# A change to a kernel

A Trainium2 kernel in raw Bass. Each change is traced through the code before it is run; then its result is given, and at the end why.

## The inputs

From the reference program:

~~~python
kernel_name = 'mk_gps_d1_gnn_r32_a1e355'
~~~

The reference program's inputs, by name, type and shape:

~~~text
x: float32 [3125, 256]
src: int32 [50000]
dst: int32 [50000]
edge_weight: float32 [50000]
L0_gnn_W: float32 [512, 256]
L0_gnn_b: float32 [256]
L0_mix_w_qkv: float32 [768, 256, 5]
L0_mix_bn_gamma: float32 [768]
L0_mix_bn_beta: float32 [768]
L0_mix_w_dw: float32 [768, 1, 5]
L0_mix_w_pw: float32 [768, 32, 1]
L0_mix_w_res: float32 [256, 512, 1]
L0_mix_b_res: float32 [256]
L0_ffn_Wr: float32 [256, 8]
L0_ffn_br: float32 [8]
L0_ffn_ln_g: float32 [8, 256]
L0_ffn_ln_b: float32 [8, 256]
L0_ffn_W1: float32 [8, 256, 1024]
L0_ffn_b1: float32 [8, 1024]
L0_ffn_W2: float32 [8, 1024, 256]
L0_ffn_b2: float32 [8, 256]
~~~

## The kernel

This version passes the check below. Parts that the changes do not touch are left out, as marked.

~~~python
from contextlib import ExitStack
import numpy as np
import concourse.bass as bass
from concourse import mybir
ALU = mybir.AluOpType
ACT = mybir.ActivationFunctionType
AX = mybir.AxisListType.X
F32 = mybir.dt.float32
# ... lines 9 to 14 stand in the diff
NT = N // T
EC = E // T
KC = 20
# ... lines 18 to 24 stand in the diff
EB = (EC * T + NT * 127) // 128
BQ = 104
assert EB <= 4 * BQ
SPARE = 4 * BQ * EG
MID = float(KG * GE // 2)
Q3 = 768
OC = Q3 // 128
NG = 16
TC = 500
NE, H = 8, 1024
TB = (2 * N + NE * 127) // 128
ZG = NE + 2
ZW = C + ZG
LA = [0, 3, 6, 9, 12, 13]
LN_ = 3
WIDE = 12
# ... lines 41 to 45 left out
AHEAD = 10
# ... lines 47 to 57 left out
MAXNORM = float(np.float32(1.0 - 1e-5))
REACH = float(np.arctanh(np.float64(MAXNORM)))
MIN_NORM = 1e-15
ATT_EPS = 1e-15
GR = 15
def need(eng, sem, count):
    if isinstance(count, int) and count <= 0:
        return
    eng.wait_ge(sem, count)
def over(eng, count, ring, body, ahead=0, peel=1):
    last = (count - ahead) // ring
    for t in range(min(peel * ring, count)):
        body(t, t % ring, t // ring)
    if last > peel:
        with eng.Fori(peel, last) as i:
            for s in range(ring):
# ... lines 74 to 79 stand in the diff
    with ExitStack() as ctx:
        def sb(name, shape, dt=F32):
            return ctx.enter_context(nc.sbuf_tensor(name, shape, dt))
        def sem(name):
            return ctx.enter_context(nc.semaphore(name))
        A = sb("arena_a", [128, OC * N])
        CC = sb("arena_c", [128, NT * C + 2 * N + GR * C])
        D = sb("arena_d", [128, 4 * H])
        ED = sb("arena_e", [128, 4 * H])
        X = sb("x", [128, NT, C])
        node = sb("node", [128, 4 * C])
        junk = [node[0:T, C * s:C * s + C] for s in range(2)]
        squares = node[0:T, 0:Q3]
        gnn2 = node[:, :].rearrange("p (k c) -> p k c", k=2)
        small = sb("small", [128, 1680])
        bn = sb("bn", [128, 50 * OC])
        def cutter(area):
            at = [0]
            def cut(n, dt=F32):
                a = area[:, at[0]:at[0] + n]
                at[0] += n
                return a if dt == F32 else a.bitcast(dt)
            return cut
        HC = A[:, :].rearrange("p (j n) -> p j n", j=OC)
# ... lines 104 to 106 left out
        S = CC[:, 0:2 * N]
        HT = S.rearrange("p (k n) -> p k n", k=2)
# ... lines 109 to 111 left out
        cut = cutter(small)
        iota, ident, tri, ones = [cut(128) for _ in range(4)]
# ... lines 114 to 129 left out
        prod = A[0:T, 0:NT * EC // 2].bitcast(F16).rearrange("p (t c k) -> p t c k", t=NT, c=KC)
        cut = cutter(A[:, NT * EC // 2:])
        same = cut((KC - 1) * EC // 2, BF16)[0:T, :].rearrange("p (s n) -> p s n", s=KC - 1)
        tile_c = cut(EC // 2, BF16)[0:T, :]
        pc = cut(EC)[0:T, :]
        e_q = cut(EC // 2, BF16)[0:T, :]
        member = A[0:T, NT * EC:NT * EC + NT * EC // 2].bitcast(BF16).rearrange("p (t c k) -> p t c k", t=NT, c=KC)
        cut = cutter(A)
        hotq = [cut(NQ * KC // 2, BF16)[0:T, :].rearrange("p (a q c) -> p a q c", q=NQ, c=2) for _ in range(2)]
        hotf = [cut(NF * NQ * KC // 2, BF16)[0:T, :].rearrange("p (a n c) -> p a n c", n=NF * NQ, c=2) for _ in range(2)]
        cut = cutter(A[:, 15000:])
        src_i, dst_i = [cut(EC, I32)[0:T, :] for _ in range(2)]
        w_e, src_f, tile_f, e1 = [cut(EC)[0:T, :] for _ in range(4)]
        zero = S[:, 3750:3750 + SPARE // BQ * GE * NF // 2]
        cut = cutter(A[:, 15000:])
# ... lines 145 to 147 left out
        cut = cutter(ED)
        field = cut(NF * EC // 2, BF16)[0:T, :].rearrange("p (f c) -> p f c", f=NF)
        iota_c = cut(128 * 4 // 2, BF16)[0:T, :].rearrange("p (n c) -> p n c", c=4)
        staged = cut(NK * GE * NF // 2)
        ebase = staged[0:T, 0:NT * NK // 2].bitcast(F16)
        stage = staged.bitcast(BF16).rearrange("p (k n) -> p k n", k=NK)
        didx = cut(NK, I32)
        keep_on = cut((NK - 1) * NT // 2 + 1, BF16)[:, 0:(NK - 1) * NT].rearrange("p (k t) -> p k t", t=NT)
        carry = [cut(GE * NF // 2, BF16)[0:NT, :] for _ in range(2)]
        gfirst_t = cut(NK)[0:NT, :]
        tile_row = ED[:, 4096 - BQ:4096].bitcast(I32)
        place_hot = A[0:NT, 10000:10000 + NK * 64].bitcast(BF16).rearrange("p (k n) -> p k n", k=NK)
        cut = cutter(ED)
        recs_raw = cut(4 * 128 * NF // 2, BF16)[0:BQ, :].rearrange("p (q e f) -> p q e f", q=4, f=NF)
        wcols = cut(4 * BQ)
        gix = cut(4 * BQ, I32)
        rowb = cut(2 * BQ, BF16)
        cut = cutter(ED)
# ... lines 166 to 174 stand in the diff
        epack = cut(1)[0:BQ, :]
        etile_i = cut(1, I32)[0:BQ, :]
        in_tile, in_chunk = [cut(NT * NK) for _ in range(2)]
        assert 2 * EC + 3 * NK * NT + 4 * NT + 6 <= 2700
        cut = cutter(R[:, GR * C - 256:])
        ident_b, tri_b, ones_b = [cut(64, BF16) for _ in range(3)]
        ident_h = cut(64, F16)
        cut = cutter(R)
        pa, pb = [cut(EC)[0:T, :] for _ in range(2)]
        e_p = bn[0:T, 40:40 + EC // 2].bitcast(BF16)
        cut = cutter(D)
        ng, gcum, gcum2, gfirst, koff, delta = [cut(NT * NK) for _ in range(6)]
        tot_b = cut(NT * NK // 2, BF16)[0:T, :]
        dest, over_, spare, keep = [cut(NK) for _ in range(4)]
        dumped = cut(NK)
        gtile, nblk, bcum = [cut(NT) for _ in range(3)]
        cut = cutter(D)
# ... lines 192 to 196 left out
        cut = cutter(D)
        oT = [cut(500).rearrange("p (k n) -> p k n", k=4) for _ in range(2)]
        osq = cut(512)[0:T, :]
        cut = cutter(bn)
# ... lines 201 to 203 left out
        cut = cutter(S)
# ... lines 205 to 209 left out
        b2f = ED[0:NE, 3660:3660 + C]
        cut = cutter(D)
        bhi, bmid, blo = [cut(C // 2, BF16)[0:NE, :] for _ in range(3)]
        zT = [cut(2 * T).rearrange("p (k n) -> p k n", k=2) for _ in range(2)]
        cut = cutter(D)
# ... lines 215 to 220 left out
        cut = cutter(D)
        gel = [cut(H) for _ in range(2)]
        W1b = [a.rearrange("p (k h) -> p k h", k=2) for a in (D[:, 2 * H:4 * H], ED[:, 0:2 * H])]
        xsb = [ED[:, 2880 + ZW * s:2880 + ZW * s + ZW] for s in range(4)]
        cut = cutter(A[:, NE * (2 * H + C // 2):])
        xeT = [cut(2 * 128).rearrange("p (k n) -> p k n", k=2) for _ in range(2)]
        ysb = [cut(C) for _ in range(2)]
        cut = cutter(ED)
# ... lines 229 to 240 left out
        cut = cutter(bn)
        fetch, home = [cut(TB, I32) for _ in range(2)]
# ... lines 243 to 247 left out
        expert_row = CC[:, NE * 8 * C:NE * 8 * C + TB].bitcast(I32)
        ps = ctx.enter_context(nc.psum_tensor("ps", [128, 8, 512], F32))
        psf = ps[:, :, :].rearrange("p b n -> p (b n)")
        def pair(b):
            return ps[0:T, 6 + b // 2 % 2, C * (b % 2):C * (b % 2) + C]
        ld_src, ld_edges, ld_w, ld_bd = sem("ld_src"), sem("ld_edges"), sem("ld_w"), sem("ld_bd")
        ld_x = [sem(f"ld_x{u}") for u in range(5)]
        ld_g = sem("ld_g")
        zeroed, bd_zeroed = sem("zeroed"), sem("bd_zeroed")
        filled = sem("filled")
        pool_c = sem("pool_c")
        dve_step, pool_step = sem("dve_step"), sem("pool_step")
        row_in = sem("row_in")
        row_out = sem("row_out")
        act_go = sem("act_go")
        mix_added, m_gb = sem("mixing_added"), sem("m_gb")
        mixed = sem("mixed")
        ft_ready, f2_ready = sem("ft_ready"), sem("f2_ready")
# ... lines 266 to 272 stand in the diff
        e_dest, e_hot, e_mm, e_stage = sem("edge_dest"), sem("edge_hot"), sem("edge_sort_mm"), sem("edge_staged")
        e_scat, e_tr, e_rec = sem("edge_scattered"), sem("edge_transposed"), sem("edge_records")
        etile_ready, tile_row_in = sem("etile_ready"), sem("tile_row_in")
        ln_ready, hb_ready = sem("ln_ready"), sem("hb_ready")
        tp_done, tp_evac = sem("tp_done"), sem("tp_evac")
        y_mm, y_ready, acc_ready, acc_init = sem("y_mm"), sem("y_ready"), sem("acc_ready"), sem("acc_init")
        y_out = [sem(f"y_stored{k}") for k in range(YB)]
        qk_mm, qk_act, qk_dve = sem("qk_mm"), sem("qk_act"), sem("qk_dve")
        bn_ready, hc_ready, bd_ready = sem("bn_ready"), sem("hc_ready"), sem("bd_ready")
        p_h, p_s, a_h, a_s, a_root = sem("mix_h"), sem("mix_s"), sem("mix_h_out"), sem("mix_s_out"), sem("mix_root")
        v_eps, a_den, v_at = sem("mix_eps"), sem("mix_den"), sem("mix_attention")
        p_tr, a_oT, a_sq, p_ft, a_out = sem("mix_tr"), sem("mix_oT"), sem("mix_sq"), sem("mix_ft"), sem("mix_out")
        recs_in = sem("recs_in")
        gix_ready = sem("gix_ready")
        gth = [sem(f"gathered{k}") for k in range(GR)]
        hot_ready, selm, g_mm, g_acc = sem("selection_hot"), sem("selection_ready"), sem("g_mm"), sem("g_acc")
# ... lines 289 to 294 left out
        l_hot, l_own, l_tile, l_mm, l_idx = sem("list_hot"), sem("list_owner"), sem("list_tile"), sem("list_mm"), sem("list_indices")
        w1_in, w2_in, b_in, b_split, b3_in = sem("w1_in"), sem("w2_in"), sem("b_in"), sem("b_split"), sem("b3_in")
        xs_in = [sem(f"xs_in{k}") for k in range(4)]
        m_xt, m_xe, m_g1, m_ge, m_g2, m_y = [sem("m_" + n) for n in ("xt", "xe", "g1", "ge", "g2", "y")]
        m_w1, dve_go = sem("m_w1"), sem("dve_go")
        gate_w = sem("gate_weights_ready")
        m_wc, m_xn = sem("m_wc"), sem("m_rows_normalised")
        added = sem("expert_added")
        block = ctx.enter_context(nc.Block())
        @block.sync
        def _(sp):
            x_t = io["x"].rearrange("(t p) c -> p t c", p=T)
            for u in range(5):
                sp.dma_start(X[0:112, 5 * u:5 * u + 5, :], x_t[0:112, 5 * u:5 * u + 5, :]).then_inc(ld_x[u], 16)
                sp.dma_start(X[112:T, 5 * u:5 * u + 5, :], x_t[112:T, 5 * u:5 * u + 5, :]).then_inc(ld_x[u], 16)
            for half in range(2):
# ... lines 311 to 317 stand in the diff
            sp.dma_start(b1T, io["b1T"]).then_inc(ld_w, 16)
            sp.dma_start(lng, io["ln_gT"].rearrange("(k p) e -> p k e", p=128)).then_inc(ld_w, 16)
            sp.dma_start(lnb, io["ln_bT"].rearrange("(k p) e -> p k e", p=128)).then_inc(ld_w, 16)
            y_t = io["y_d"].rearrange("(t p) c -> p t c", p=T)
            for t in range(NT):
                sp.wait_ge(y_ready, t + 1)
                sp.dma_start(y_t[:, t, :], ybuf[t % YB]).then_inc(y_out[t % YB], 16)
                if t == AHEAD + 4:
                    sp.wait_ge(etile_ready, 1)
                    sp.dma_start(tile_row[0:1, :], etile_i).then_inc(tile_row_in, 16)
                    sp.wait_ge(e_dest, 1)
                    sp.dma_start(wq, io["w_qT"].rearrange("(k p) c -> p k c", p=128)).then_inc(ld_w, 16)
                    sp.dma_start(dw, io["w_dw"]).then_inc(ld_w, 16)
                    sp.dma_start(gamma, io["bn_gamma"]).then_inc(ld_w, 16)
                    sp.dma_start(beta, io["bn_beta"]).then_inc(ld_w, 16)
                    sp.dma_start(wres, io["w_resT"].rearrange("(k p) c -> p k c", p=128)).then_inc(ld_w, 16)
                    sp.dma_start(bres, io["b_res"].partition_broadcast(T)).then_inc(ld_w, 16)
            sp.wait_ge(e_scat, 16 * NK)
            sp.dma_start(recs_raw.rearrange("p q e f -> p q (e f)")[:, 0:2, :],
                         io["rec_d"][0:SPARE, :].rearrange("(q p g) n -> p q (g n)", q=4, p=BQ)[:, 0:2, :]).then_inc(recs_in, 16)
# ... lines 338 to 365 left out
            sp.dma_start(z_t[112:T, :, C:ZW], gates[112:T, :, :]).then_inc(g_out, 16)
            for e in (5, 6):
                load_w2(e)
            out_t = io["out"][0:N, :].rearrange("(t p) c -> p t c", p=T)
            for u in range(5):
                t = 5 * u
                sp.dma_start(out_t[0:112, t:t + 5, :], X[0:112, t:t + 5, :]).then_inc(base_out, 16)
                sp.dma_start(out_t[112:T, t:t + 5, :], X[112:T, t:t + 5, :]).then_inc(base_out, 16)
        @block.gpsimd
        def _(pool):
            P = nc.gpsimd
            count = [0]
            def chain(ins):
                count[0] += 1
                ins.then_inc(pool_step, 1)
# ... lines 381 to 409 stand in the diff
            pool.wait_ge(e_groups, 1)
            pool.wait_ge(pool_c, 10)
            places = pcol.to_broadcast([128, NK])
            P.tensor_scalar(gcmp, gfirst_k, pcol, None, ALU.is_le)
            P.tensor_scalar(over_, gcum_k[:, :, NT - 1], pcol, None, ALU.is_le)
            chain(P.tensor_tensor(spare, spare, places, ALU.subtract))
            pool.wait_ge(e_part, 1)
            chain(P.tensor_tensor(over_[:, 0:NK - 1], over_[:, 0:NK - 1], dumped[:, 0:NK - 1], ALU.add))
            P.tensor_scalar(keep, over_, -1.0, 1.0, ALU.mult, ALU.add)
            chain(P.tensor_tensor(spare, spare, over_, ALU.mult))
            P.tensor_tensor(spare, spare, places, ALU.add)
            pool.wait_ge(e_small, 1)
            chain(P.tensor_tensor(delta_k, nblk.unsqueeze(1).to_broadcast([128, NK, NT]), step_k, ALU.subtract))
            P.tensor_copy(koff_k[:, :, 0:1], delta_k[:, :, 0:1])
            chain(P.tensor_tensor(koff_k[:, :, 1:NT], delta_k[:, :, 1:NT], delta_k[:, :, 0:NT - 1], ALU.subtract))
            chain(P.tensor_tensor(gcmp, gcmp, koff_k, ALU.mult))
            pool.sem_inc(e_offs, 1)
            for k in range(1, NK):
                P.tensor_scalar(place_hot[:, k, :], iota[0:NT, :], gfirst_t[:, k:k + 1], None, ALU.is_equal).then_inc(e_place, 1)
            pool.wait_ge(e_dest, 1)
            pool.wait_ge(filled, 16)
# ... lines 431 to 434 left out
            P.memset(bd, 0.0).then_inc(bd_zeroed, 1)
            for k in range(YB):
                pool.wait_ge(y_out[k], 16 * len(range(k, NT, YB)))
            pool.wait_ge(gix_ready, 1)
# ... lines 439 to 446 left out
            P.tensor_tensor(lg, oh1, wgt1.unsqueeze(2).to_broadcast(lift), ALU.mult)
            chain(P.tensor_tensor(cand, oh2, wgt2.unsqueeze(2).to_broadcast(lift), ALU.mult))
            P.tensor_tensor(gates[:, :, 0:NE], lg, cand, ALU.add).then_inc(g_ready, 1)
# ... lines 450 to 470 left out
        def _(pe):
            pe.wait_ge(e_mem, 1)
            for c in range(KC):
                mm = nc.tensor.matmul(ps[0:T, 0, 0:NT * NK], ident_b[0:T, 0:T], member[:, :, c, :], start=(c == 0), stop=(c == KC - 1))
            mm.then_inc(e_cnt, 1)
            pe.wait_ge(e_pairs, 1)
            for d in range(1, KC):
                lo = NK * d if d > 1 else 0
                nc.tensor.matmul(ps[0:T, 3, lo:EC], ident_b[0:T, 0:T], same[:, d - 1, lo:EC], start=(d == 1), stop=False)
# ... lines 480 to 483 left out
            def turn(t):
                pe.wait_ge(hb_ready, t + 1)
                need(pe, tp_evac, t - 1)
                for k in range(2):
                    mm = nc.tensor.transpose(ps[:, 4 - 2 * (t % 2), 128 * k:128 * k + T],
                                             hb[t % 2][:, 128 * k:128 * k + 128], ident[0:T, 0:T])
                mm.then_inc(tp_done, 1)
            def nodes(t):
# ... lines 492 to 494 left out
                for k in range(2):
                    mm = nc.tensor.matmul(ps[0:T, 5 + t % 3, :], HT[:, k, T * t:T * t + T], gnn2[:, k, :], start=(k == 0), stop=(k == 1))
                mm.then_inc(y_mm, 1)
            def tile(t):
                if t + 1 < NT:
                    turn(t + 1)
                nodes(t)
# ... lines 502 to 504 left out
            for u in range(5):
                pe.wait_ge(e_prod, u + 1)
                for t in range(5 * u, 5 * u + 5):
                    mm = nc.tensor.matmul(ps[0:T, 3, 0:EC], ident_h[0:T, 0:T], prod[:, t, :, :].rearrange("p c k -> p (c k)"),
                                          start=False, stop=(t == NT - 1))
            mm.then_inc(e_slot, 1)
            for t in range(EARLY, AHEAD):
                tile(t)
            for k in range(NK):
                pe.wait_ge(e_hot, k + 1)
                need(pe, e_stage, k - 1)
                for c in range(KC):
                    mm = nc.tensor.matmul(ps[:, k % 2, 0:NF * NQ], hotp[k % 2][:, c // 4, :, c % 4], hotf[k % 2][:, c // 2, :, c % 2],
                                          start=(c == 0), stop=(k == 0 and c == KC - 1))
                    if k >= 1 and c == KC // 2:
                        if k == 1:
                            pe.wait_ge(e_part, 1)
                            pe.wait_ge(e_read, 1)
                        pe.wait_ge(e_stage, k)
                        nc.tensor.matmul(ps[0:NT, 3, 0:NF * NQ], keep_on[:, k - 1, :], stage[:, k - 1, :], start=True, stop=True).then_inc(e_left, 1)
                if k >= 1:
                    pe.wait_ge(e_place, k)
                    pe.wait_ge(e_carry, k)
# ... lines 528 to 542 stand in the diff
            pe.wait_ge(y_ready, NT)
            pe.wait_ge(acc_ready, NT)
            def sum_edges(b):
                pe.wait_ge(gth[b % GR], 16 * (b // GR + 1))
                pe.wait_ge(selm, b + 1)
                if b % 2 == 0:
                    need(pe, g_acc, b - 2)
                nc.tensor.matmul(pair(b), sel[b % SR], ring[:, b % GR, :], start=True, stop=True).then_inc(g_mm, 1)
            pe.wait_ge(ld_w, 16 * 11)
            def project(n):
                i, j = n // OC, n % OC
                w = min(TC, N - i * TC)
                need(pe, qk_act, n - OC + 1)
                for k in range(2):
                    mm = nc.tensor.matmul(ps[:, j, 0:w], wq[:, k, 128 * j:128 * j + 128], HT[:, k, i * TC:i * TC + w],
                                          start=(k == 0), stop=(k == 1))
                mm.then_inc(qk_mm, 1)
# ... lines 560 to 565 left out
            def channel_rows(t):
# ... lines 567 to 569 left out
                for j in range(OC):
                    mm = nc.tensor.transpose(psf[0:T, 128 * j:128 * j + 128], HC[:, j, T * t:T * t + T], ident)
                mm.then_inc(p_h, 1)
            def channel_sums(t):
                pe.wait_ge(bd_ready, 1)
                need(pe, a_s, t)
                for j in range(OC):
                    mm = nc.tensor.matmul(psf[0:T, 1024 + 128 * j:1152 + 128 * j], HC[:, j, T * t:T * t + T], bd[:, j, :],
                                          start=True, stop=True)
                mm.then_inc(p_s, 1)
            def mix_transpose(t):
                pe.wait_ge(v_at, 5 * (t + 1))
                need(pe, a_oT, t)
                for k in range(4):
                    mm = nc.tensor.transpose(ps[:, 4, 128 * k:128 * k + T], o[t % 2][:, 128 * k:128 * k + 128], ident[0:T, 0:T])
                mm.then_inc(p_tr, 1)
            def mix_out(t):
                pe.wait_ge(a_oT, t + 1)
                need(pe, a_out, t)
                for k in range(4):
                    mm = nc.tensor.matmul(ps[0:T, 5, 0:C], oT[t % 2][:, k, :], wres[:, k, :],
                                          start=(k == 0), stop=(k == 3))
                mm.then_inc(p_ft, 1)
# ... lines 593 to 614 left out
            def logits(t):
                pe.wait_ge(z_T, t + 1)
                for k in range(2):
                    mm = nc.tensor.matmul(ps[0:T, 7, NE * t:NE * (t + WIDE)], zT[t % 2][:, k, :],
                                          Wr[:, k, :].unsqueeze(1).to_broadcast([128, WIDE, NE]), start=(k == 0), stop=(k == 1))
                mm.then_inc(z_lg, 1)
            def token_transposes(t):
                pe.wait_ge(n_x, t + 1)
                need(pe, z_T, t - 1)
                for k in range(2):
                    mm = nc.tensor.transpose(ps[:, t % 2, 128 * k:128 * k + T], X[0:T, t, 128 * k:128 * k + 128], ident[0:T, 0:T])
                mm.then_inc(z_tr, 1)
# ... lines 627 to 636 left out
            for g in range(len(LA) - 1):
# ... lines 638 to 640 left out
                for i in range(4 * LA[g], min(4 * LA[g + 1], 2 * NT)):
                    a = i // 4 - LA[g]
                    mm = nc.tensor.matmul(ps[:, 2, 0:2 * TB], lists[g % 2][:, a, :, i % 4],
                                          owner[g % 2][:, a, 1:3, :, i % 4].rearrange("p f b -> p (f b)"),
                                          start=(i == 0), stop=(i == 2 * NT - 1))
                mm.then_inc(l_mm, 1)
# ... lines 647 to 649 left out
            def ex_x(b, s, r):
                need(pe, m_xn, b + 1)
                need(pe, m_xe, 2 * b)
                for k in range(2):
                    mm = nc.tensor.transpose(ps[:, 6, 128 * k:128 * k + 128], xsb[s][:, 128 * k:128 * k + 128], ident)
                mm.then_inc(m_xt, 1)
            def ex_1(b, s):
# ... lines 657 to 659 left out
                for j in range(8):
                    for k in range(2):
                        mm = nc.tensor.matmul(psf[:, 1024 * s + 128 * j:1024 * s + 128 * j + 128],
                                              W1b[s][:, k, 128 * j:128 * j + 128], xeT[s][:, k, :],
                                              start=(k == 0), stop=(k == 1))
                mm.then_inc(m_g1, 1)
            def ex_2(b, s, e):
# ... lines 667 to 670 left out
                for k in range(8):
                    mm = nc.tensor.matmul(out, gel[s][:, 128 * k:128 * k + 128], W2[:, ds(e, 1), k, :], start=False, stop=(k == 7))
                mm.then_inc(m_g2, 1)
# ... lines 674 to 679 left out
                    ex_x(b + 1, (s + 1) % 4, r + (s + 1) // 4)
                if isinstance(b, int) and b == 1:
                    pe.wait_ge(w2_in, 16 * NE)
                if not isinstance(b, int) or b >= 1:
                    ex_2(b - 1, (s + 1) % 2, expert_of(b - 1))
            over(pe, TB, 4, experts, ahead=1)
            ex_2(TB - 1, (TB - 1) % 2, expert_of(TB - 1))
        @block.scalar
        def _(act):
            act.dma_start(src_i, io["src"].rearrange("(p c) -> p c", p=T)).then_inc(ld_src, 16)
            act.dma_start(dst_i, io["dst"].rearrange("(p c) -> p c", p=T)).then_inc(ld_edges, 16)
            act.dma_start(w_e, io["edge_weight"].rearrange("(p c) -> p c", p=T)).then_inc(ld_edges, 16)
            act.wait_ge(row_in, 1)
            nc.scalar.activation(nrm, tmpa, ACT.Sqrt).then_inc(row_out, 1)
            act.wait_ge(row_in, 2)
            nc.scalar.activation(tmpb, tmpa, ACT.Sqrt).then_inc(row_out, 1)
# ... lines 696 to 707 stand in the diff
                                     ACT.Copy).then_inc(tp_evac, 1)
            def nodes_out(t):
                act.wait_ge(y_mm, t + 1)
                need(act, y_out[t % YB], 16 * (t // YB))
                nc.scalar.activation(ybuf[t % YB], ps[0:T, 5 + t % 3, C:2 * C], ACT.Copy, scale=rs1[:, t:t + 1]).then_inc(y_ready, 1)
                nc.scalar.activation(ACC[:, t, :], ps[0:T, 5 + t % 3, 0:C], ACT.Copy, scale=rs1[:, t:t + 1]).then_inc(acc_ready, 1)
            def tile(t):
                if t + 2 < NT:
                    make_h(t + 2)
                if t + 1 < NT:
                    turn_out(t + 1)
                nodes_out(t)
            def stage_out(k):
                act.wait_ge(e_mm, k + 1)
                nc.scalar.activation(stage[:, k, :].rearrange("p (e f) -> p f e", f=NF),
                                     ps[:, k % 2, 0:NF * NQ].rearrange("p (f q) -> p f q", f=NF), ACT.Copy).then_inc(e_stage, 1)
            make_h(0)
            make_h(1)
            turn_out(0)
            for t in range(AHEAD):
                tile(t)
            def carry_out(k):
                act.wait_ge(e_left, k + 1)
                nc.scalar.activation(carry[k % 2].rearrange("p (f e) -> p f e", f=NF),
# ... lines 732 to 739 stand in the diff
            act.dma_start(recs_raw.rearrange("p q e f -> p q (e f)")[:, 2:4, :],
                          io["rec_d"][0:SPARE, :].rearrange("(q p g) n -> p q (g n)", q=4, p=BQ)[:, 2:4, :]).then_inc(recs_in, 16)
            act.wait_ge(gix_ready, 1)
            act.wait_ge(e_rec, 3)
            def select(b):
                if b >= EB:
                    return
                act.wait_ge(hot_ready, b // 8 + 1)
                need(act, g_mm, b - SR + 1)
                nc.scalar.activation(sel[b % SR], hot[b // 8 % 2][:, :, b % 8], ACT.Copy, scale=wcols[:, b:b + 1]).then_inc(selm, 1)
            def project_out(n):
                i, j = n // OC, n % OC
                w = min(TC, N - i * TC)
                act.wait_ge(qk_mm, n + 1)
                nc.scalar.activation(HC[:, j, i * TC:i * TC + w], ps[:, j, 0:w], ACT.Copy).then_inc(qk_act, 1)
            AH = 6
# ... lines 756 to 769 left out
            def rows_out(t):
                act.wait_ge(p_h, t + 1)
                need(act, v_at, 5 * (t - 1))
                h = psf[0:T, 0:Q3]
# ... lines 774 to 776 left out
            def sums_out(t):
                act.wait_ge(p_s, t + 1)
                s2 = psf[0:T, 1024:1024 + Q3]
# ... lines 780 to 854 left out
            def gelu(b, s, r):
# ... lines 856 to 858 left out
                for j in range(8):
                    ins = nc.scalar.activation(gel[s % 2][:, 128 * j:128 * j + 128],
                                               psf[:, 1024 * (s % 2) + 128 * j:1024 * (s % 2) + 128 * j + 128], ACT.Gelu,
# ... lines 862 to 873 left out
        def _(v):
            V = nc.vector
            count = [0]
            def chain(ins):
                count[0] += 1
                ins.then_inc(dve_step, 1)
                v.wait_ge(dve_step, count[0])
# ... lines 881 to 883 left out
            v.wait_ge(pool_c, 2)
            V.tensor_scalar(tri, iota, pcol, None, ALU.is_gt)
            V.tensor_scalar(tri_b, iota, pcol, None, ALU.is_gt)
            V.tensor_scalar(ident_b, iota, pcol, None, ALU.is_equal)
            V.tensor_scalar(ident_h, iota, pcol, None, ALU.is_equal)
            V.tensor_scalar(ident, iota, pcol, None, ALU.is_equal)
            v.wait_ge(ld_src, 16)
            chain(V.tensor_copy(src_f, src_i))
            chain(V.tensor_scalar(e1, src_f, 1.0 / T, down(T), ALU.mult, ALU.add))
            chain(V.tensor_scalar(tile_f, e1, ROUND, -ROUND, ALU.add, ALU.add))
            chain(V.tensor_copy(tile_c.rearrange("p (c k) -> p k c", c=KC), tile_f.rearrange("p (k c) -> p k c", k=NK)))
            for t in range(NT):
                hit = V.tensor_scalar(member[:, t, :, :].rearrange("p c k -> p (c k)"), tile_c, float(t), None, ALU.is_equal)
            hit.then_inc(e_mem, 1)
            V.memset(same[:, 0, 0:NK], 0.0)
# ... lines 899 to 908 stand in the diff
                    st = V.bn_stats(stats[:, t, :], X[0:T, t, :])
            chain(st)
            def layer_aggr():
                chain(V.tensor_tensor(tmpa, stats[:, :, 2], stats[:, :, 5], ALU.add))
                V.tensor_tensor(mean_, stats[:, :, 1], stats[:, :, 4], ALU.add)
                chain(V.tensor_tensor(tmpb, stats[:, :, 1], stats[:, :, 4], ALU.subtract))
                chain(V.scalar_tensor_tensor(tmpb, tmpb, 0.25, tmpb, ALU.mult, ALU.mult))
                chain(V.tensor_scalar(mean_, mean_, 0.5, None, ALU.mult))
                chain(V.scalar_tensor_tensor(var_, tmpa, 1.0 / C, tmpb, ALU.mult, ALU.add))
            layer_aggr()
            chain(V.tensor_scalar(tmpa, var_, LN_EPS, None, ALU.add))
            v.sem_inc(row_in, 1)
            tk = "p (t k) -> p t k"
            kt = "p (k t) -> p k t"
            v.wait_ge(e_cnt, 1)
            V.tensor_copy(tot_b, ps[0:T, 0, 0:NT * NK]).then_inc(e_totb, 1)
            v.wait_ge(row_out, 1)
            chain(V.reciprocal(rstd, nrm))
# ... lines 927 to 933 stand in the diff
            v.wait_ge(row_out, 2)
            chain(V.tensor_scalar(nrm, tmpb, MIN_NORM, None, ALU.max))
            chain(V.tensor_scalar(tmpb, nrm, MAXNORM, None, ALU.min))
            V.tensor_scalar(cc_, tmpb, -1.0, 1.0, ALU.mult, ALU.add)
            chain(V.tensor_scalar(tmpa, tmpb, 1.0, None, ALU.add))
            chain(V.reciprocal(cc_, cc_))
            V.tensor_tensor(tmpa, tmpa, cc_, ALU.mult).then_inc(row_in, 1)
            chain(V.tensor_tensor(sq_h, tmpb, tmpb, ALU.mult))
            chain(V.tensor_scalar(sq_s, sq_h, 0.2, 1.0 / 3, ALU.mult, ALU.add))
            chain(V.tensor_tensor(sq_s, sq_s, sq_h, ALU.mult))
            chain(V.tensor_scalar(sq_s, sq_s, 1.0, None, ALU.add))
            chain(V.reciprocal(nrm, nrm))
            v.wait_ge(row_out, 3)
            chain(V.scalar_tensor_tensor(s1, tmpc, 0.5, nrm, ALU.mult, ALU.mult))
            chain(V.tensor_tensor(sq_s, sq_s, s1, ALU.subtract))
# ... lines 949 to 954 left out
            below, before_ = in_tile, delta
            V.tensor_scalar(ng, gcum2, 1.0 / GE, up(GE), ALU.mult, ALU.add)
            chain(V.tensor_scalar(below, before_, 1.0 / GE, down(GE), ALU.mult, ALU.add))
            V.tensor_scalar(ng, ng, ROUND, -ROUND, ALU.add, ALU.add)
            chain(V.tensor_scalar(below, below, ROUND, -ROUND, ALU.add, ALU.add))
            chain(V.tensor_tensor(koff.rearrange("p (k t) -> p t k", k=NK), ng.rearrange(tk, t=NT), below.rearrange(tk, t=NT), ALU.subtract))
            chain(V.tensor_tensor_scan(gcum, in_chunk, koff, 0.0, ALU.mult, ALU.add))
            chain(V.tensor_tensor(gfirst, gcum, koff, ALU.subtract))
            chain(V.tensor_tensor(gcum2.rearrange(tk, t=NT), gfirst.rearrange("p (k t) -> p t k", k=NK), below.rearrange(tk, t=NT), ALU.subtract))
            chain(V.scalar_tensor_tensor(koff[0:T, :], gcum2[0:T, :], float(GE), before_[0:T, :], ALU.mult, ALU.add))
# ... lines 965 to 971 left out
            chain(V.tensor_scalar(nblk, ng_t[:, :, NK - 1], 1.0 / EG, up(EG), ALU.mult, ALU.add))
            chain(V.tensor_scalar(nblk, nblk, ROUND, -ROUND, ALU.add, ALU.add))
            chain(V.tensor_tensor_scan(bcum, nblk, nblk, 0.0, ALU.add, ALU.max))
            chain(V.tensor_tensor(nblk, bcum, nblk, ALU.subtract))
            chain(V.tensor_scalar(nblk, nblk, float(EG), None, ALU.mult))
            v.sem_inc(e_small, 1)
            chain(V.tensor_tensor(ng_t[:, :, 0:NK - 1], ng_t[:, :, 0:NK - 1], below_t[:, :, 1:NK], ALU.subtract))
# ... lines 979 to 982 left out
            own = in_chunk[0:NT, :].rearrange("p (k t) -> p k t", k=NK)
# ... lines 984 to 986 left out
            def slots(lo, hi):
                cols = slice(KC * lo, KC * hi)
                chain(V.tensor_scalar(pa.rearrange("p (k c) -> p k c", k=NK)[:, lo:hi, :],
                                      ps[0:T, 3, 0:EC].rearrange("p (c k) -> p k c", c=KC)[:, lo:hi, :], MID, None, ALU.add))
                chain(V.tensor_scalar(pb[:, cols], pa[:, cols], 1.0 / GE, down(GE), ALU.mult, ALU.add))
                chain(V.tensor_scalar(e_p[:, cols], pb[:, cols], ROUND, -ROUND, ALU.add, ALU.add))
                chain(V.scalar_tensor_tensor(e_q[:, cols], e_p[:, cols], -float(GE), pa[:, cols], ALU.mult, ALU.add))
            def block_tiles():
                nb = BQ
                v.wait_ge(pool_c, 10)
                chain(V.tensor_tensor(ecmp, jcol[0:nb, :].unsqueeze(2).to_broadcast([nb, 4, NT]),
                                      bcum[0:nb, :].unsqueeze(1).to_broadcast([nb, 4, NT]), ALU.is_ge))
                chain(V.tensor_reduce(etile, ecmp, AX, ALU.add))
                chain(V.tensor_scalar(etile, etile, NT - 1.0, None, ALU.min))
                chain(V.tensor_copy(epack, etile[:, 3:4]))
                for q in (2, 1):
# ... lines 1003 to 1009 stand in the diff
                h = k % 2
                need(v, e_mm, k - 1)
                V.tensor_tensor(hotp[h], e_p[:, cols].rearrange("p (a c) -> p a c", c=4).unsqueeze(2).to_broadcast([T, KC // 4, 128, 4]),
                                iota_c.unsqueeze(1).to_broadcast([T, KC // 4, 128, 4]), ALU.is_equal)
                two = [T, KC // 2, NQ, 2]
                chain(V.tensor_tensor(hotq[h], e_q[:, cols].rearrange("p (a c) -> p a c", c=2).unsqueeze(2).to_broadcast(two),
                                      iota_c[:, 0:NQ, 0:2].unsqueeze(1).to_broadcast(two), ALU.is_equal))
                for f in range(NF):
                    last = V.tensor_tensor(hotf[h][:, :, NQ * f:NQ * f + NQ, :], hotq[h],
                                           field[:, f, cols].rearrange("p (a c) -> p a c", c=2).unsqueeze(2).to_broadcast(two), ALU.mult)
                last.then_inc(e_hot, 1)
                if k == 1:
                    slots(2, NK)
                    v.sem_inc(e_read, 1)
                    v.wait_ge(e_offs, 1)
                    chain(V.tensor_reduce(dest, gcmp, AX, ALU.add))
                    chain(V.tensor_tensor(dest, dest, keep, ALU.mult))
                    V.tensor_tensor(didx, dest, spare, ALU.add).then_inc(e_dest, 1)
                if k == 2:
                    block_tiles()
            v.wait_ge(ld_g, 48)
            v.wait_ge(acc_ready, NT)
            v.wait_ge(e_scat, 16 * NK)
            HB = NT // 2
            def bias(lo, hi):
                V.tensor_tensor(ACC[:, lo:hi, :], ACC[:, lo:hi, :], bg[0:T, :].unsqueeze(1).to_broadcast([T, hi - lo, C]),
# ... lines 1036 to 1051 stand in the diff
                if 8 * n >= EB:
                    return
                need(v, selm, min(8 * (n - 1), EB))
                V.tensor_tensor(hot[n % 2], rowb[:, 8 * n:8 * n + 8].unsqueeze(1).to_broadcast([128, T, 8]), iota_g,
                                ALU.is_equal).then_inc(hot_ready, 1)
            hots(0)
            hots(1)
            bias(HB, NT)
            v.wait_ge(tile_row_in, 16)
            v.wait_ge(acc_init, 2)
            rows = {}
            def digits(b):
                if b % 4 or b >= EB:
                    return
                packed = v.value_load(tile_row[0:1, b // 4:b // 4 + 1], min_val=0, max_val=32 ** 4 - 1)
                for i in range(min(4, EB - b)):
# ... lines 1068 to 1108 left out
            V.tensor_tensor(bnb, beta, bnb, ALU.subtract).then_inc(bn_ready, 1)
# ... lines 1110 to 1170 left out
            chain(V.tensor_tensor(b2f, b2f, bhi, ALU.subtract))
            chain(V.tensor_copy(bmid, b2f))
            chain(V.tensor_tensor(b2f, b2f, bmid, ALU.subtract))
# ... lines 1174 to 1212 left out
            V.tensor_scalar(late, iota[0:T, 0:T], pcol[0:T, :], None, ALU.is_le)
            V.tensor_copy(iota_4, iota[0:T, :].unsqueeze(2).to_broadcast([T, 128, 4]))
# ... lines 1215 to 1219 left out
            V.tensor_copy(tile_b[:, 0:2 * NT].rearrange("p (t c) -> p t c", c=2), iota[0:T, 0:NT].unsqueeze(2).to_broadcast([T, NT, 2]))
            V.tensor_scalar(emin, iota[0:T, 0:NE], -100.0, None, ALU.add)
            V.tensor_scalar(pone, pcol, 1.0, None, ALU.add)
            chain(V.tensor_scalar(ppad, pcol, float(N + 1), None, ALU.add))
# ... lines 1224 to 1238 left out
            chain(V.tensor_tensor(part, br[0:T, :].unsqueeze(1).to_broadcast(lift), part, ALU.subtract))
# ... lines 1240 to 1242 left out
            eidx = iota[0:T, 0:NE].unsqueeze(1).to_broadcast(lift)
# ... lines 1244 to 1254 left out
            V.tensor_tensor(e21, m2, m1, ALU.subtract).then_inc(row_in, 1)
# ... lines 1256 to 1262 left out
            V.tensor_tensor(pos, cs, ps[0:T, 0, 0:200], ALU.subtract)
            chain(V.tensor_tensor(adj8, bend, bexp, ALU.subtract))
# ... lines 1265 to 1294 left out
            def block_experts():
                chain(V.tensor_tensor(bcmp, iota[0:1, 0:TB].unsqueeze(2).to_broadcast([1, TB, NE]),
# ... lines 1297 to 1310 left out
            chain(V.scalar_tensor_tensor(lcol, ps[:, 2, TB:2 * TB], float(T), ocol, ALU.mult, ALU.add))
# ... lines 1312 to 1350 left out
def kernel(x, src, dst, edge_weight, L0_gnn_W, L0_gnn_b, L0_mix_w_qkv, L0_mix_bn_gamma, L0_mix_bn_beta,
# ... lines 1352 to 1370 left out
    io["rec_d"] = nc.dram_tensor("rec_d", (SPARE + NK * 128, GE * NF), BF16, kind="Internal").ap()
# ... lines 1372 to 1374 left out
~~~

## The check

Each version is built for the chip and then run in the instruction-level simulator with its race detector on. The run must end, and the outputs must be finite and agree with the reference within bounds. A version can fail by a data race, a semaphore race, a deadlock, NaN or inf, wrong values, a read of memory that it has not written, or a refusal by the build. The simulator fills memory that was never written with NaN and refuses most reads of bytes that still belong to an earlier tile.

## Change 1, to the kernel above

~~~diff
--- before.py
+++ after.py
@@ -9,6 +9,7 @@
 BF16 = mybir.dt.bfloat16
 F16 = mybir.dt.float16
 I32 = mybir.dt.int32
+I16 = mybir.dt.int16
 ds = bass.ds
 N, C, E = 3125, 256, 50000
 T = 125
@@ -18,7 +19,8 @@
 NK = EC // KC
 GE = 32
 NQ = GE
-NF = 6
+NF = 5
+CODE = 0x3000
 EG = 128 // GE
 KG = (KC * T + 2 * NT * (GE - 1)) // GE
 assert NK * KC == EC and KG <= 128
@@ -74,6 +76,8 @@
                 body(i * ring + s, s, i)
     for t in range(max(peel, last) * ring, count):
         body(t, t % ring, t // ring)
+def tiles_to(k):
+    return AHEAD + min((NT - AHEAD) * k // (NK - 1), NT - AHEAD)
 def mark(seg):
     return G1 + (EB - GT - G1) * seg // SEG
 def build(nc, io):
@@ -166,9 +170,8 @@
         hot = [cut(T * 4, BF16).rearrange("p (n c) -> p n c", c=8) for _ in range(2)]
         cut = cutter(ED[:, 2656:])
         sel = [cut(T) for _ in range(SR)]
-        sel_f = ED[:, 2656:2656 + 4 * BQ]
         cut = cutter(R)
-        bits_a, bits_b = [cut(EC, I32)[0:T, :] for _ in range(2)]
+        cut(2 * EC)
         gcmp = cut(NK * NT).rearrange("p (k t) -> p k t", k=NK)
         ecmp = cut(4 * NT)[0:BQ, :].rearrange("p (q t) -> p q t", q=4)
         etile = cut(4)[0:BQ, :]
@@ -266,7 +269,7 @@
         e_tile, e_mem, e_pairs, e_field = sem("edge_tiles"), sem("edge_members"), sem("edge_pairs"), sem("edge_fields")
         e_part, e_read, e_place = sem("edge_partial_groups"), sem("edge_places_read"), sem("edge_first_places")
         e_left, e_carry = sem("edge_groups_left"), sem("edge_groups_carried")
-        e_bits, e_offs = sem("edge_bits"), sem("edge_offsets")
+        e_offs = sem("edge_offsets")
         e_cnt, e_totb, e_pre = sem("edge_counts"), sem("edge_counts_copied"), sem("edge_prefixes")
         e_groups, e_small = sem("edge_groups"), sem("edge_tile_totals")
         e_prod, e_slot = sem("edge_products"), sem("edge_slots_summed")
@@ -311,7 +314,7 @@
                 sp.dma_start(gnn2[:, :, C * half:C * half + C],
                              io["gnn_W"][C * half:C * half + C, :].rearrange("(k p) c -> p k c", k=2)).then_inc(ld_g, 16)
             sp.dma_start(bg[0:T, :], io["gnn_b"].partition_broadcast(T)).then_inc(ld_g, 16)
-            sp.wait_ge(zeroed, 1 + 2 * (SPARE // BQ // EG))
+            sp.wait_ge(zeroed, 1 + SPARE // BQ // EG)
             sp.dma_start(io["rec_d"][0:SPARE, :].rearrange("(p j) f -> p (j f)", p=BQ), zero[0:BQ, :].bitcast(BF16)).then_inc(filled, 16)
             sp.dma_start(Wr, io["Wr"].rearrange("(k p) e -> p k e", p=128)).then_inc(ld_w, 16)
             sp.dma_start(br[0:T, :], io["br"].partition_broadcast(T)).then_inc(ld_w, 16)
@@ -381,29 +384,25 @@
                 pool.wait_ge(pool_step, count[0])
             P.iota(iota, [[1, 128]], base=0, channel_multiplier=0, allow_small_or_imprecise_dtypes=True).then_inc(pool_c, 1)
             P.iota(pcol, [[0, 1]], base=0, channel_multiplier=1, allow_small_or_imprecise_dtypes=True).then_inc(pool_c, 1)
-            P.memset(zero, 0.0).then_inc(zeroed, 1)
-            pool.wait_ge(zeroed, 1)
-            empty = zero.bitcast(BF16).rearrange("p (b g e f) -> p b (g e) f", g=EG, e=GE, f=NF)
-            for b in range(SPARE // BQ // EG):
-                P.iota(empty[:, b, :, 0], [[0, 128]], base=512 * b, channel_multiplier=0, allow_small_or_imprecise_dtypes=True).then_inc(zeroed, 1)
-                P.iota(empty[:, b, :, 1], [[1, 128]], base=0, channel_multiplier=0, allow_small_or_imprecise_dtypes=True).then_inc(zeroed, 1)
+            for mask, n in ((in_tile, NK), (in_chunk, NT)):
+                m3 = mask.rearrange("p (a b) -> p a b", b=n)
+                P.memset(m3[:, :, 0:1], 0.0).then_inc(pool_c, 1)
+                P.memset(m3[:, :, 1:n], 1.0).then_inc(pool_c, 1)
+            pool.wait_ge(ld_edges, 32)
+            chain(P.tensor_copy(field[:, 2, :], w_e))
+            chain(P.tensor_tensor(w_e, w_e, field[:, 2, :], ALU.subtract))
+            chain(P.tensor_copy(field[:, 3, :], w_e))
+            P.tensor_tensor(field[:, 4, :], w_e, field[:, 3, :], ALU.subtract).then_inc(e_field, 1)
             P.iota(jcol, [[1, 4]], base=0, channel_multiplier=4, allow_small_or_imprecise_dtypes=True).then_inc(pool_c, 1)
             P.iota(spare, [[128, NK]], base=SPARE, channel_multiplier=1,
                    allow_small_or_imprecise_dtypes=True).then_inc(pool_c, 1)
             P.iota(iota_c, [[1, 128], [0, 4]], base=0, channel_multiplier=0, allow_small_or_imprecise_dtypes=True).then_inc(pool_c, 1)
             P.iota(iota_g, [[1, T], [0, 8]], base=0, channel_multiplier=0, allow_small_or_imprecise_dtypes=True).then_inc(pool_c, 1)
-            for mask, n in ((in_tile, NK), (in_chunk, NT)):
-                m3 = mask.rearrange("p (a b) -> p a b", b=n)
-                P.memset(m3[:, :, 0:1], 0.0).then_inc(pool_c, 1)
-                P.memset(m3[:, :, 1:n], 1.0).then_inc(pool_c, 1)
-            pool.wait_ge(ld_edges, 32)
-            pool.wait_ge(e_bits, 2)
-            P.tensor_copy(field[:, 1, :], bits_a)
-            P.tensor_copy(field[:, 0, :], bits_b)
-            chain(P.tensor_copy(field[:, 3, :], w_e))
-            chain(P.tensor_tensor(w_e, w_e, field[:, 3, :], ALU.subtract))
-            chain(P.tensor_copy(field[:, 4, :], w_e))
-            P.tensor_tensor(field[:, 5, :], w_e, field[:, 4, :], ALU.subtract).then_inc(e_field, 1)
+            P.memset(zero, 0.0).then_inc(zeroed, 1)
+            pool.wait_ge(zeroed, 1)
+            empty = zero.bitcast(I16).rearrange("p (b g e f) -> p b (g e) f", g=EG, e=GE, f=NF)
+            for b in range(SPARE // BQ // EG):
+                P.iota(empty[:, b, :, 0], [[1, 128]], base=CODE + 512 * b, channel_multiplier=0, allow_small_or_imprecise_dtypes=True).then_inc(zeroed, 1)
             kt = "p (k t) -> p k t"
             gfirst_k, gcum_k, koff_k, delta_k = [a.rearrange(kt, k=NK) for a in (gfirst, gcum, koff, delta)]
             step_k = gcum2.rearrange("p (t k) -> p k t", t=NT)
@@ -528,15 +527,15 @@
                     mm = nc.tensor.matmul(ps[:, k % 2, 0:NF * NQ], place_hot[:, k, :],
                                           carry[(k - 1) % 2], start=False, stop=True)
                 mm.then_inc(e_mm, 1)
-                if AHEAD + k < NT:
-                    tile(AHEAD + k)
+                for t in range(tiles_to(k), tiles_to(k + 1)):
+                    tile(t)
             pe.wait_ge(e_stage, NK)
             pe.wait_ge(recs_in, 32)
             psb = psf[:, 0:NF * 256].bitcast(BF16).rearrange("p (f n) -> p f n", f=NF)
             for f in range(NF):
                 for q in range(4):
                     mm = nc.tensor.transpose(psb[:, f, 128 * q:128 * q + BQ], recs_raw[:, q, :, f], ident_b[0:BQ, 0:BQ])
-                if f == 1:
+                if f == 0:
                     mm.then_inc(e_tr, 1)
             mm.then_inc(e_tr, 1)
             pe.wait_ge(e_rec, 3)
@@ -696,12 +695,13 @@
             act.wait_ge(row_in, 3)
             nc.scalar.activation(tmpc, tmpa, ACT.Ln).then_inc(row_out, 1)
             act.wait_ge(ln_ready, 1)
-            act.wait_ge(filled, 16)
             def make_h(t):
                 need(act, tp_done, t - 1)
                 nc.scalar.activation(hb[t % 2], X[0:T, t, :], ACT.Identity, bias=hbias[:, t:t + 1],
                                      scale=scl[:, t:t + 1]).then_inc(hb_ready, 1)
             def turn_out(t):
+                if t == 5:
+                    act.wait_ge(filled, 16)
                 act.wait_ge(tp_done, t + 1)
                 nc.scalar.activation(HT[:, :, T * t:T * t + T],
                                      ps[:, 4 - 2 * (t % 2), 0:256].rearrange("p (k n) -> p k n", k=2)[:, :, 0:T],
@@ -732,8 +732,8 @@
                                      ps[0:NT, 3, 0:NF * NQ].rearrange("p (e f) -> p f e", f=NF), ACT.Copy).then_inc(e_carry, 1)
             for k in range(NK):
                 stage_out(k)
-                if AHEAD + k < NT:
-                    tile(AHEAD + k)
+                for t in range(tiles_to(k), tiles_to(k + 1)):
+                    tile(t)
                 if k + 1 < NK:
                     carry_out(k)
             act.wait_ge(e_scat, 16 * NK)
@@ -899,10 +899,9 @@
             for d in range(1, KC):
                 pair_ = V.tensor_tensor(same[:, d - 1, NK * d:EC], tile_c[:, NK * d:EC], tile_c[:, 0:EC - NK * d], ALU.is_equal)
             pair_.then_inc(e_pairs, 1)
-            V.scalar_tensor_tensor(field[:, 2, :], tile_f, -float(T), src_f, ALU.mult, ALU.add).then_inc(e_field, 1)
+            V.scalar_tensor_tensor(field[:, 1, :], tile_f, -float(T), src_f, ALU.mult, ALU.add).then_inc(e_field, 1)
             v.wait_ge(ld_edges, 32)
-            V.tensor_scalar(bits_a, dst_i, 127, None, ALU.bitwise_and).then_inc(e_bits, 1)
-            V.tensor_scalar(bits_b, dst_i, -128, None, ALU.bitwise_and).then_inc(e_bits, 1)
+            V.tensor_scalar(field[:, 0, :].bitcast(I16), dst_i, float(CODE), None, ALU.add).then_inc(e_field, 1)
             for u in range(5):
                 v.wait_ge(ld_x[u], 32)
                 for t in range(5 * u, 5 * u + 5):
@@ -927,7 +926,7 @@
             chain(V.tensor_tensor(tmpa, var_, rstd, ALU.mult))
             V.scalar_tensor_tensor(tmpa, tmpa, float(C), rstd, ALU.mult, ALU.mult).then_inc(row_in, 1)
             v.wait_ge(e_pre, 1)
-            v.wait_ge(pool_c, 10)
+            v.wait_ge(pool_c, 6)
             chain(V.tensor_tensor_scan(gcum2, in_tile, ps[:, 2, 0:NT * NK], 0.0, ALU.mult, ALU.add))
             chain(V.tensor_tensor(delta, gcum2, ps[:, 2, 0:NT * NK], ALU.subtract))
             gcum_k, gfirst_k = gcum.rearrange(kt, k=NK), gfirst.rearrange(kt, k=NK)
@@ -1003,7 +1002,8 @@
                     chain(V.scalar_tensor_tensor(epack, epack, 32.0, etile[:, q:q + 1], ALU.mult, ALU.add))
                 V.scalar_tensor_tensor(etile_i, epack, 32.0, etile[:, 0:1], ALU.mult, ALU.add).then_inc(etile_ready, 1)
             v.wait_ge(e_slot, 1)
-            v.wait_ge(e_field, 2)
+            v.wait_ge(e_field, 3)
+            v.wait_ge(pool_c, 10)
             slots(0, 2)
             for k in range(NK):
                 cols = slice(KC * k, KC * k + KC)
@@ -1036,16 +1036,14 @@
                                 ALU.add).then_inc(acc_init, 1)
             bias(0, HB)
             v.wait_ge(e_tr, 1)
-            psb = psf[:, 0:NF * 256].bitcast(BF16).rearrange("p (f q n) -> p f q n", f=NF, q=4)[:, :, :, 0:BQ]
+            codes, psb = [psf[:, 0:NF * 256].bitcast(d).rearrange("p (f q n) -> p f q n", f=NF, q=4)[:, :, :, 0:BQ] for d in (I16, BF16)]
             w4, row4, gix4 = [a.rearrange("p (q n) -> p q n", q=4) for a in (wcols, rowb, gix)]
-            high4 = sel_f.rearrange("p (q n) -> p q n", q=4)
-            chain(V.tensor_copy(high4, psb[:, 0, :, :]))
-            V.tensor_tensor(gix4, high4, psb[:, 1, :, :], ALU.add).then_inc(gix_ready, 1)
+            V.tensor_scalar(gix4, codes[:, 0, :, :], -float(CODE), 0.0, ALU.add, ALU.max).then_inc(gix_ready, 1)
             v.wait_ge(e_tr, 2)
-            V.tensor_copy(row4, psb[:, 2, :, :])
-            chain(V.tensor_copy(w4, psb[:, 3, :, :]))
+            V.tensor_copy(row4, psb[:, 1, :, :])
+            chain(V.tensor_copy(w4, psb[:, 2, :, :]))
+            chain(V.tensor_tensor(w4, w4, psb[:, 3, :, :], ALU.add))
             chain(V.tensor_tensor(w4, w4, psb[:, 4, :, :], ALU.add))
-            chain(V.tensor_tensor(w4, w4, psb[:, 5, :, :], ALU.add))
             v.wait_ge(gix_ready, 1)
             v.sem_inc(e_rec, 3)
             def hots(n):
~~~

### Trace

1. Hunks in order.
- I16 is added. NF goes 6→5 and CODE = 0x3000. With EC = 400, KC = 20, NK = 20, GE = 32, EG = 4 this resizes field, staged, carry, hotf, recs_raw, zero, the rec_d rows and the psb view.
- `tiles_to` spreads tiles 10..24 over the NK chunks in PE and ACT.
- sel_f, bits_a, bits_b and e_bits go; `cut(2 * EC)` holds their place in R.
- SP's `zeroed` target becomes 1 + 4.
- The Pool preamble is reordered: masks first, then the weight fields 2..4, the iotas, then zero and the int16 codes. pool_c and e_field counts move.
- PE: e_tr first increments after f == 0. ACT: the `filled` wait moves into turn_out(5).
- DVE: fields 1 and 0 each increment e_field; waits become pool_c 6, e_field 3, pool_c 10; decoding uses a codes view.

2. Is the code exact? dst is at most 3124, so the code lies in 12288..15412, or 0x3000..0x3C34. Read as bf16 these are positive, finite and normal, the smallest being 2^-31. The one-hot product, the fp32 sum with zeros and the ACT copy to bf16 keep the value. The DVE add on int32 is done in fp32, below 2^24. An empty place gives 0 - 12288, and the max with 0 makes it row 0, with weight 0. Spare places give 512*b + 0..127 for b = 0..3, as before. This closes.

3. Are the new operands legal? `codes` is a 2-byte VectorE read of PSUM, which the Trainium skill's PSUM page allows at element alignment. The output gix is int32 in SBUF. The PE transpose writes its input dtype uncast, into unit-step runs of 104 elements starting at 128*q; these are even and word aligned, so every pair is one aligned word.

4. pool_c. iota and pcol make 2, the four mask memsets 6, jcol 7, spare 8, iota_c 9, iota_g 10. DVE scans with in_tile after 6, and `v.wait_ge(pool_c, 10)` stands before the first iota_c use. Pool's own wait for 10 before using spare is still met. Closed.

5. e_field. DVE gives 2 and Pool gives 1, total 3, and the wait is for all 3. The Pool chain is copy w_e → field 2, subtract, copy → field 3, subtract → field 4. Each read of a Pool result is chained. dst_i is read after ld_edges 32.

6. Does moving zero late cause an overwrite or a deadlock? zero has 16*32*5/2 = 1280 words, S[3750:5030]. HT at k = 1 begins at 3125 + 125t: t = 4 ends at 3750 and t = 5 starts there. k = 0 ends at 3125. So turn_out(5) is the first writer in the zone, and it waits for `filled`. The memset gives zeroed 1 and four iotas give 5, which SP waits for. Pool before that needs only pool_c work and ld_edges, whose DMAs ACT issues first. No cycle.

7. tiles_to: k = 0,1,2,3 gives 10,10,11,12; k = 6 gives 14, k = 7 gives 15; k = 18 gives 24; k = 19 and 20 give 25. Chunk 0 runs none, chunk 6 runs tile 14, chunk 18 runs tile 24, chunk 19 none. All fifteen tiles run once. PE does e_mm then the tiles; ACT does stage_out(k), the same tiles, then carry_out(k). PE's e_left for carry_out(k) comes in chunk k+1, after the tiles. The orders match. SP at y tile 14 waits for etile_ready and e_dest, produced by DVE at k = 2 and k = 1, before then. No deadlock appears.

8. ED layout. field 0:1000, iota_c 1000:1256, staged 1256:2856, didx to 2876, keep_on to 3114, carry to 3274, gfirst_t to 3294; tile_row at 3992 is clear. Later recs_raw 0:1280, wcols to 1696, gix to 2112, rowb to 2320, hot 0:1000, sel from 2656. The recs DMA on SP waits for e_scat 16*NK. hots(0) is written after DVE's e_tr 2 wait, so recs_raw is read out by then. ACT writes sel after its e_scat wait. Closed.

9. The record transposes. `psf[:, 0:NF * 256]` viewed as bf16 gives each f 512 elements, or 256 fp32 columns. A bank holds 512. So f = 0 is bank 0 columns 0:256, f = 1 is bank 0 columns 256:512, f = 2 and 3 are bank 1, and f = 4 is the first half of bank 2. Before the change e_tr rose after f == 1, exactly when bank 0 was complete, and PE went on in bank 1. Now `if f == 0: mm.then_inc(e_tr, 1)`, and PE's next four transposes (f = 1, q = 0..3) write bank 0 on all 128 partitions.

10. Does anything hold DVE off bank 0 meanwhile? Its lines are `v.wait_ge(e_tr, 1)`, then `V.tensor_scalar(gix4, codes[:, 0, :, :], ...)`. That reads bank 0, all partitions. The e_tr 2 wait comes after this read. On the PE side there is no wait between the f = 0 and f = 1 transposes; the e_rec wait follows the loop. So the DVE read and the PE writes for f = 1 are unordered in one bank and in every quadrant, although their bytes are disjoint.

11. Could timing hide it? bias(0, HB) runs on DVE before the read and PE waits for recs_in, so in one schedule the transposes may be over already. That is no ordering. The Trainium skill's PSUM page says two engines in one bank × quadrant at once raise a collision even at disjoint columns, and asks for a semaphore guard by bank.

12. Other reads: w4 and row4 are read after e_tr 2, when all transposes are complete. f = 4 in bank 2 follows PE's e_stage NK wait, and ACT's stage_out(19) comes after tile 24's turns. Closed.

13. Weighing: encoding, counts, overlaps and order all close. The one fault is the earlier e_tr increment, which leaves PE writing bank 0 while DVE reads it. The forecast is a PSUM bank conflict at the gix decode; the remaining doubt is whether the detector objects to disjoint bytes of one bank when timing may separate them.

Verdict before the run: it fails with a data race (chance of passing: 21 in 100).

### Result

The version failed with a data race.

~~~text
PsumBankConflict: PSUM bank conflict (core 0): DVE READ(ps) and the earlier PE WRITE(ps) both use PSUM bank 0, partitions 0-31, and nothing orders them: the earlier instruction is PE instruction #612 and engine DVE is only synchronized with PE instructions through #608.
Prior Instruction I-3395 :  PE Matmult out=[dt.bfloat16@ps_set+896:[[8192, 128], [1, 104]]] in=[dt.bfloat16@arena_c_set+32468:[[32980, 104], [1, 104]], dt.bfloat16@arena_e_set+1921:[[8192, 104], [5, 128]]] start_tensor_calc=True stop_tensor_calc=True is_transpose=True tile_size=(128, 128) tile_position=(0, 0) 
Current Instruction I-10081 : DVE TensorScalarPtr wait:S[edge_transposed]>=1 out=[dt.int32@arena_e_set+1696:[[4096, 128], [1, 416]]] in=[dt.int16@ps_set:[[8192, 128], [128, 4], [1, 104]], -12288, 0] op0=AluOpType.add reverse0=False op1=AluOpType.max reverse1=False apply_transpose=False is_tensor_scalar_addr=False is_scalar_tensor_tensor=False is_tensor_tensor_scan=False negate_second_output=False  update:S[gix_ready]++1
~~~

## Trying a fix

Steps 9 and 10 found it: PE #612 is the f = 1, q = 3 transpose (ps_set+896 in bank 0), while edge_transposed>=1 covers only #608, the last of f = 0. The first increment must follow f = 1, the last write to bank 0.

~~~diff
--- before.py
+++ after.py
@@ -536,5 +536,5 @@
                 for q in range(4):
                     mm = nc.tensor.transpose(psb[:, f, 128 * q:128 * q + BQ], recs_raw[:, q, :, f], ident_b[0:BQ, 0:BQ])
-                if f == 0:
+                if f == 1:
                     mm.then_inc(e_tr, 1)
             mm.then_inc(e_tr, 1)
~~~

With the increment after f = 1, all eight transposes into bank 0 precede the gix4 read, and PE continues in banks 1 and 2. The count still ends at 2, so no wait changes and no space is used. The remaining reads follow e_tr 2. What remains is a fault later in the kernel, in left-out lines or in the int16 decoding, which this stop may have hidden. Chance of passing: 88 in 100.

The patched version passed the check.

The run confirms that order restored on bank 0 clears the conflict and that no further fault shows in the simulator; the patched version was not run on a chip. The patch cures the fault. It gives up the earlier signal, so the `gix4` decode can no longer overlap field 1's transposes. Making DVE wait for `e_tr` 2 before that decode would also mend it, with more order than needed.

## Why change 1 failed

The deciding rule is that two engines in one bank × quadrant must be ordered whatever the bytes. The message and the Trainium skill's PSUM page both give it. Before the change the increment followed `if f == 1:`, so bank 0 was finished when DVE was woken. On a chip an overlap in time raises `PSUM_COLLISION`, and colliding reads mostly return wrong data. Whether the two accesses overlap in time on a chip was not tested.

The trace in hindsight. Steps 9 and 10 decided it, and they hold.

The result settles the doubt in steps 11 and 13: the detector objects to disjoint bytes of one bank, and `bias(0, HB)` ahead of the read gives no order. The patched version's pass is in keeping with the closures on codes, counts, layout and tile order in the simulator; it proves nothing about the chip.

To carry over. When a semaphore increment moves earlier in a run of PE writes, or the fields are renumbered, recompute which 2 KiB PSUM bank and which quadrants each write occupies. Then check that every PE write to a bank × quadrant that the woken engine accesses is ordered before or after that access.
